# A change to a kernel

A Trainium2 kernel in Tile for eight cores. Each change is traced through the code before it is run; then its result is given, and at the end why.

## The inputs

From the reference program:

~~~python
kernel_name = 'mk_adaln_ffn_d1_seqx_r2_286705'
~~~

The reference program's inputs, by name, type and shape, before any split over the cores:

~~~text
x: bfloat16 [2, 2048, 512]
cond_1024: bfloat16 [2, 512]
L0_cond_Wx: bfloat16 [512, 512]
L0_cond_Wh: bfloat16 [512, 512]
L0_cond_b: bfloat16 [512]
L0_ffn_w1: bfloat16 [2048, 512]
L0_ffn_b1: bfloat16 [2048]
L0_ffn_w2: bfloat16 [512, 2048]
L0_ffn_b2: bfloat16 [512]
~~~

## The kernel

This version passes the check below.

~~~python
import numpy as np
from contextlib import ExitStack
import concourse.bass as bass
import concourse.tile as tile
from concourse import mybir
F32 = mybir.dt.float32
F16 = mybir.dt.float16
BF16 = mybir.dt.bfloat16
ALU = mybir.AluOpType
ACTF = mybir.ActivationFunctionType
AX = mybir.AxisListType
PSUM = bass.MemoryType.PSUM
W = 18
L = 4
S = W + L
TOWN = 256
C = TOWN // L
CC = C + 1
HC = -(-S // L)
PITCH = CC + (CC % 2)
GROUP = [list(range(8))]
def input_shard_spec():
    cores = ("core_a", "core_b", "hbm")
    return {"L0_ffn_w1": (cores, None), "L0_ffn_w2": (cores, None)}
def kernel(tc, ins, outs):
    nc = tc.nc
    x, cond = ins["x"], ins["cond_1024"]
    Wx, Wh, rb = ins["L0_cond_Wx"], ins["L0_cond_Wh"], ins["L0_cond_b"]
    w1, b1, w2, b2 = ins["L0_ffn_w1"], ins["L0_ffn_b1"], ins["L0_ffn_w2"], ins["L0_ffn_b2"]
    out = outs[0]
    es = ExitStack()
    with es:
        P = es.enter_context(tc.sbuf_pool(name="main", bufs=1))
        hp = es.enter_context(tc.sbuf_pool(name="hist", bufs=3))
        wp = es.enter_context(tc.sbuf_pool(name="work", bufs=2))
        flags_np = np.zeros((8, 2), np.float32)
        flags_np[1:, 0] = 1.0
        flags_np[0, 1] = 1.0
        flags_d = nc.inline_tensor(flags_np, name="rank_flags")
        eye_d = nc.inline_tensor(np.eye(128, dtype=np.float32), name="eye_f32")
        pid = nc.sync.partition_id()
        xv = x[:, :, :].rearrange("b (c j) d -> b c (j d)", j=L)
        xo = P.tile([128, L, 512], BF16, name="xo")
        halo = P.tile([2 * HC, L, 512], BF16, name="halo")
        for b in range(2):
            nc.sync.dma_start(
                out=xo[b * C:(b + 1) * C, :, :].rearrange("p j d -> p (j d)"),
                in_=xv[b, bass.ds(pid * C, C), :])
        hoff = nc.s_assert_within(pid * C - HC * (pid > 0), 0, 7 * C)
        for b in range(2):
            nc.sync.dma_start(
                out=halo[b * HC:(b + 1) * HC, :, :].rearrange("p j d -> p (j d)"),
                in_=xv[b, bass.ds(hoff, HC), :])
        flags = P.tile([128, 2], F32, name="flags")
        nc.sync.dma_start(out=flags[:], in_=flags_d[bass.ds(pid, 1), :].broadcast_to([128, 2]))
        wxs = P.tile([128, 4, 512], BF16, name="wxs")
        whs = P.tile([128, 4, 512], BF16, name="whs")
        nc.scalar.dma_start(out=wxs[:], in_=Wx[:, :].rearrange("(k p) h -> p k h", p=128))
        nc.gpsimd.dma_start(out=whs[:], in_=Wh[:, :].rearrange("(k p) h -> p k h", p=128))
        small = P.tile([28, 128], BF16, name="small")
        nc.scalar.dma_start(out=small[0:4, :], in_=rb[:].rearrange("(m p) -> m p", p=128))
        nc.scalar.dma_start(out=small[4:12, :], in_=cond[:, :].rearrange("b (k p) -> (b k) p", p=128))
        nc.scalar.dma_start(out=small[12:28, :], in_=b1[:].rearrange("(m p) -> m p", p=128))
        eye = P.tile([128, 128], F32, name="eye")
        nc.scalar.dma_start(out=eye[:], in_=eye_d[:, :])
        eyeb = P.tile([128, 128], BF16, name="eyeb")
        nc.vector.tensor_copy(eyeb[:], eye[:])
        eyeh = P.tile([128, 128], F16, name="eyeh")
        nc.vector.tensor_copy(eyeh[:], eye[:])
        w1s = P.tile([128, 2, 512], BF16, name="w1s")
        nc.gpsimd.dma_start(out=w1s[:], in_=w1[:, :].rearrange("(h p) d -> p h d", p=128))
        w2s = P.tile([64, 2048], BF16, name="w2s")
        nc.gpsimd.dma_start(out=w2s[:], in_=w2[:, :])
        b2s = P.tile([128, 512], BF16, name="b2s")
        nc.gpsimd.dma_start(out=b2s[:], in_=b2[:].unsqueeze(0).broadcast_to([128, 512]))
        xT = P.tile([128, 4, L, 128], BF16, name="xT")
        xTh = P.tile([128, 4, L, 2 * HC], BF16, name="xTh")
        xw = P.tile([128, 4, L, 2, HC + C], F32, name="xw")
        smT = P.tile([128, 28], F32, name="smT")
        h0T = P.tile([128, 8], BF16, name="h0T")
        zero = P.tile([128, 512], BF16, name="zero")
        nc.vector.memset(zero[:], 0.0)
        hfin = [P.tile([128, L, 4, PITCH], F16, name=f"hfin{b}") for b in range(2)]
        hwarm = [P.tile([128, 4, PITCH], F16, name=f"hwarm{b}") for b in range(2)]
        mxh = P.tile([128, 2 * L], F32, name="mxh")
        msg1 = P.tile([128, 2], F32, name="msg1")
        rn = ExitStack()
        pp = rn.enter_context(tc.psum_pool(name="pro", bufs=1))
        NB = 2
        ps = [[pp.tile([128, 512], F32, name=f"ps{b}{i}") for i in range(NB)] for b in range(2)]
        pt = rn.enter_context(tc.psum_pool(name="ptr", bufs=2))
        px = rn.enter_context(tc.psum_pool(name="pxw", bufs=1))
        tsm = pt.tile([128, 1024], BF16, name="tr")
        nc.tensor.transpose(tsm[:, 0:28], small[:], eyeb[0:28, 0:28])
        nc.vector.tensor_copy(smT[:], tsm[:, 0:28])
        nc.vector.tensor_copy(h0T[:], tsm[:, 4:12])
        for b in range(2):
            for i in range(NB):
                nc.tensor.matmul(ps[b][i][:], lhsT=eyeb[:], rhs=zero[:], start=True, stop=True,
                                 skip_group_check=True)
        def project(j):
            tp = pt.tile([128, 1024], BF16, name="tr")
            for k in range(4):
                nc.tensor.transpose(tp[:, k * 128:(k + 1) * 128], xo[:, j, k * 128:(k + 1) * 128], eyeb[:])
            for k in range(4):
                nc.tensor.transpose(tp[:, 512 + k * 2 * HC:512 + (k + 1) * 2 * HC],
                                    halo[:, j, k * 128:(k + 1) * 128], eyeb[0:2 * HC, 0:2 * HC])
            nc.vector.tensor_copy(xT[:, :, j, :], tp[:, 0:512].rearrange("p (k t) -> p k t", k=4))
            nc.vector.tensor_copy(xTh[:, :, j, :], tp[:, 512:512 + 8 * HC].rearrange("p (k t) -> p k t", k=4))
            po = px.tile([128, 4, 128], F32, name="po")
            ph = px.tile([128, 512], F32, name="ph")
            for m in range(4):
                for k in range(4):
                    nc.tensor.matmul(po[:, m, :], lhsT=wxs[:, k, m * 128:(m + 1) * 128], rhs=xT[:, k, j, :],
                                     start=(k == 0), stop=(k == 3))
            for m in range(4):
                for k in range(4):
                    nc.tensor.matmul(ph[:, m * 2 * HC:(m + 1) * 2 * HC], lhsT=wxs[:, k, m * 128:(m + 1) * 128],
                                     rhs=xTh[:, k, j, :], start=(k == 0), stop=(k == 3))
            for m in range(4):
                nc.vector.tensor_scalar(
                    out=xw[:, m, j, :, HC:], in0=po[:, m, :].rearrange("p (b c) -> p b c", b=2),
                    scalar1=smT[:, m:m + 1], scalar2=None, op0=ALU.add)
                nc.vector.tensor_scalar(
                    out=xw[:, m, j, :, 0:HC],
                    in0=ph[:, m * 2 * HC:(m + 1) * 2 * HC].rearrange("p (b c) -> p b c", b=2),
                    scalar1=smT[:, m:m + 1], scalar2=flags[:, 0:1], op0=ALU.add, op1=ALU.mult)
            if j == 0:
                p0 = px.tile([128, 512], F32, name="ph")
                for m in range(4):
                    for k in range(4):
                        nc.tensor.matmul(p0[:, m * 2:m * 2 + 2], lhsT=whs[:, k, m * 128:(m + 1) * 128],
                                         rhs=h0T[:].rearrange("p (b k) -> p k b", b=2)[:, k, :],
                                         start=(k == 0), stop=(k == 3))
                nc.vector.scalar_tensor_tensor(
                    out=xw[:, :, 0, :, HC], in0=p0[:, 0:8].rearrange("p (m b) -> p m b", m=4),
                    scalar=flags[:, 1:2], in1=xw[:, :, 0, :, HC], op0=ALU.mult, op1=ALU.add)
        def xslice(s, b):
            t = s - S
            j = t % L
            off = (t - j) // L + HC
            return xw[:, :, j, b, off:off + CC]
        hcur = [None, None]
        for s in range(S):
            if s < L:
                project((s - S) % L)
            for b in range(2):
                if s >= W:
                    ho = hfin[b][:, s - W, :, 0:CC]
                elif s == W - 1:
                    ho = hwarm[b][:, :, 0:CC]
                else:
                    ht = hp.tile([128, 4, PITCH], F16, name=f"h{b}")
                    ho = ht[:, :, 0:CC]
                if s == 0:
                    nc.scalar.activation(ho, xslice(s, b), ACTF.Tanh)
                else:
                    pst = ps[b][s % NB]
                    pv = pst[:, 0:4 * CC].rearrange("p (m c) -> p m c", m=4)
                    nc.vector.tensor_copy(pv, xslice(s, b))
                    for m in range(4):
                        for k in range(4):
                            nc.tensor.matmul(pv[:, m, :], lhsT=whs[:, k, m * 128:(m + 1) * 128],
                                             rhs=hcur[b][:, k, :], start=False, stop=(k == 3),
                                             skip_group_check=True)
                    nc.scalar.activation(ho, pv, ACTF.Tanh)
                hcur[b] = ho
                if s >= W:
                    nc.vector.tensor_reduce(mxh[:, (s - W) * 2 + b:(s - W) * 2 + b + 1], hfin[b][:, s - W, :, 1:CC],
                                            AX.XY, ALU.max)
        dv = P.tile([128, 2, 4, C], F32, name="dv")
        for b in range(2):
            nc.vector.tensor_tensor(dv[:, b], hwarm[b][:, :, 1:CC], hfin[b][:, L - 1, :, 0:C], ALU.subtract)
        nc.vector.tensor_reduce(msg1[:, 1:2], dv[:].rearrange("p b m c -> p (b m c)"), AX.X, ALU.max, apply_absolute_value=True)
        nc.vector.tensor_reduce(msg1[:, 0:1], mxh[:], AX.X, ALU.max)
        MS = 1024 + 1024 + 4 + 128
        msg = P.tile([128, MS], BF16, name="msg")
        wall = P.tile([128, 8, MS], BF16, name="wall")
        am = P.tile([128, 4], F32, name="am")
        inv = P.tile([128, 4], F32, name="inv")
        for hh in range(2):
            nc.vector.tensor_reduce(am[:, hh:hh + 1], w1s[:, hh, :], AX.X, ALU.max, apply_absolute_value=True)
        nc.vector.tensor_reduce(am[0:64, 2:3], w2s[:], AX.X, ALU.max, apply_absolute_value=True)
        sw = P.tile([128, 4], F32, name="sw")
        for lo, hi, n in ((0, 2, 128), (2, 3, 64)):
            nc.vector.tensor_scalar(sw[0:n, lo:hi], am[0:n, lo:hi], 1e-8, 1.0 / 127.0, ALU.max, ALU.mult)
            nc.vector.reciprocal(inv[0:n, lo:hi], sw[0:n, lo:hi])
        w1q = P.tile([128, 2, 512], F16, name="w1q")
        for hh in range(2):
            nc.vector.tensor_scalar(w1q[:, hh, :], w1s[:, hh, :], inv[:, hh:hh + 1], 1536.0, ALU.mult, ALU.add)
        w2q = P.tile([64, 2048], F16, name="w2q")
        nc.vector.tensor_scalar(w2q[:], w2s[:], inv[0:64, 2:3], 1536.0, ALU.mult, ALU.add)
        t1 = pt.tile([128, 4, 256], F16, name="tr")
        for hh in range(2):
            for k in range(4):
                nc.tensor.transpose(t1[:, k, hh * 128:(hh + 1) * 128], w1q[:, hh, k * 128:(k + 1) * 128], eyeh[:])
        nc.vector.tensor_scalar(msg[:, 0:1024], t1[:].rearrange("p k f -> p (k f)"), 1536.0, None, ALU.subtract)
        t2 = pt.tile([128, 16, 64], F16, name="tr")
        for fb in range(16):
            nc.tensor.transpose(t2[:, fb, :], w2q[:, fb * 128:(fb + 1) * 128], eyeh[0:64, 0:64])
        nc.vector.tensor_scalar(msg[:, 1024:2048], t2[:].rearrange("p k f -> p (k f)"), 1536.0, None, ALU.subtract)
        nc.vector.tensor_copy(msg[:, 2048:2052].bitcast(F32), sw[:, 0:2])
        t3 = px.tile([128, 64], F32, name="ph")
        nc.tensor.transpose(t3[:], sw[0:64, 2:3].broadcast_to([64, 128]), eye[0:64, 0:64])
        nc.vector.tensor_copy(msg[:, 2052:2180].bitcast(F32), t3[:])
        with tc.collective(replica_groups=GROUP, shared_outs=[wall[:]], sems=1, stream="w") as cc:
            inc = cc.remote_dma_broadcast_einops(wall[:], msg[:], remote_sem=cc.sems[0], repeat="R p f -> S p R f")
            cc.wait_inc(cc.sems[0], inc, acquire=[wall[:]])
        def global_max(msgt, n, pool, name):
            allm = P.tile([128, 8, n], F32, name=f"allm{name}")
            with tc.collective(replica_groups=GROUP, shared_outs=[allm[:]], sems=1, stream=name) as cc:
                inc = cc.remote_dma_broadcast_einops(allm[:], msgt[:], remote_sem=cc.sems[0],
                                                     repeat="R p f -> S p R f")
                cc.wait_inc(cc.sems[0], inc, acquire=[allm[:]])
            red = P.tile([128, n], F32, name=f"red{name}")
            nc.vector.tensor_reduce(red[:], allm[:].rearrange("p r n -> p n r"), AX.X, ALU.max)
            res = P.tile([128, n], F32, name=f"res{name}")
            tp = pool.tile([128, n, 128], F32, name="gm")
            for i in range(n):
                nc.tensor.transpose(tp[:, i, :], red[:, i:i + 1].broadcast_to([128, 128]), eye[:])
            nc.vector.tensor_reduce(res[:], tp[:], AX.X, ALU.max)
            return res
        rn.close()
        fp = es.enter_context(tc.psum_pool(name="ffn", bufs=4, reuse_waits="tile"))
        gp = es.enter_context(tc.psum_pool(name="gmx", bufs=1, reuse_waits="tile"))
        g1 = global_max(msg1, 2, gp, "g1")
        s1 = P.tile([128, 1], F32, name="s1")
        i1 = P.tile([128, 1], F32, name="i1")
        nc.vector.tensor_scalar(s1[:], g1[:, 0:1], 1e-8, 1.0 / 255.0, ALU.max, ALU.mult)
        nc.vector.reciprocal(i1[:], s1[:])
        q1a = P.tile([128, 4, L, 2, C], F16, name="q1a")
        q1 = P.tile([128, 4, L, 2, C], BF16, name="q1")
        for b in range(2):
            for j in range(L):
                nc.vector.tensor_scalar(q1a[:, :, j, b, :], hfin[b][:, j, :, 1:CC], i1[:], 1024.0, ALU.mult, ALU.add)
        for k in range(4):
            nc.vector.tensor_scalar(q1[:, k], q1a[:, k], 1024.0, 1024.0, ALU.max, ALU.subtract)
        MAGIC = 12582912.0
        sw1 = wall[:, :, 2048:2052].bitcast(F32)
        sc1 = P.tile([128, 16], F32, name="sc1")
        nc.vector.tensor_scalar(sc1[:].rearrange("p (r h) -> p r h", r=8), sw1, s1[:], None, ALU.mult)
        bq1 = P.tile([128, 16], F32, name="bq1")
        r1 = P.tile([128, 16], F32, name="r1")
        nc.vector.reciprocal(r1[:], sc1[:])
        nc.vector.tensor_tensor(bq1[:], smT[:, 12:28], r1[:], ALU.mult)
        nc.vector.tensor_scalar(bq1[:], bq1[:], MAGIC, MAGIC, ALU.add, ALU.subtract)
        nc.vector.tensor_tensor(bq1[:], bq1[:], sc1[:], ALU.mult)
        h1 = P.tile([128, 16, 512], F32, name="h1")
        mx2 = P.tile([128, 16], F32, name="mx2")
        for fb in range(16):
            R, hh = fb // 2, fb % 2
            pf = fp.tile([128, 512], F32, name="pf")
            for k in range(4):
                nc.tensor.matmul(pf[:], lhsT=wall[:, R, k * 256 + hh * 128:k * 256 + hh * 128 + 128],
                                 rhs=q1[:, k].rearrange("p j b c -> p (j b c)"), start=(k == 0), stop=(k == 3))
            nc.scalar.activation(h1[:, fb, :], pf[:], ACTF.Relu, bias=bq1[:, fb:fb + 1], scale=sc1[:, fb:fb + 1])
            nc.vector.tensor_reduce(mx2[:, fb:fb + 1], h1[:, fb, :], AX.X, ALU.max)
        msg2 = P.tile([128, 1], F32, name="msg2")
        nc.vector.tensor_reduce(msg2[:], mx2[:], AX.X, ALU.max)
        g2 = global_max(msg2, 1, gp, "g2")
        s2 = P.tile([128, 1], F32, name="s2")
        i2 = P.tile([128, 1], F32, name="i2")
        nc.vector.tensor_scalar(s2[:], g2[:], 1e-8, 1.0 / 255.0, ALU.max, ALU.mult)
        nc.vector.reciprocal(i2[:], s2[:])
        q2 = P.tile([128, 16, 512], BF16, name="q2")
        sc2 = P.tile([128, 512], F32, name="sc2")
        bq2 = P.tile([128, 512], F32, name="bq2")
        xb = P.tile([128, L, 512], F32, name="xb")
        for j in range(L):
            for q in range(4):
                qa = wp.tile([128, 4, 128], F16, name="qa")
                nc.vector.tensor_scalar(qa[:], h1[:, q * 4:q * 4 + 4, j * 128:(j + 1) * 128], i2[:], 1024.0,
                                        ALU.mult, ALU.add)
                nc.vector.tensor_scalar(q2[:, q * 4:q * 4 + 4, j * 128:(j + 1) * 128], qa[:], 1024.0, None, ALU.subtract)
            if j == 0:
                sw2 = wall[:, :, 2052:2180].bitcast(F32)
                nc.gpsimd.tensor_scalar(sc2[:].rearrange("p (r h) -> p r h", r=8), sw2, s2[:], None, ALU.mult)
                r2 = P.tile([128, 512], F32, name="r2")
                nc.vector.reciprocal(r2[:], sc2[:])
                nc.gpsimd.tensor_tensor(bq2[:], b2s[:], r2[:], ALU.mult)
                nc.gpsimd.tensor_scalar(bq2[:], bq2[:], MAGIC, MAGIC, ALU.add, ALU.subtract)
                nc.gpsimd.tensor_tensor(bq2[:], bq2[:], sc2[:], ALU.mult)
                for jj in range(L):
                    nc.gpsimd.tensor_tensor(xb[:, jj, :], xo[:, jj, :], bq2[:], ALU.add)
        gath = P.tile([128, L, 8, 512], BF16, name="gath")
        ob = P.tile([128, L, 512], BF16, name="ob")
        outv = out[:, :, :].rearrange("b (r c j) d -> j b c r d", r=8, j=L)
        for j in range(L):
            po2 = fp.tile([128, 512], F32, name="pf")
            for fb in range(16):
                nc.tensor.matmul(po2[:], lhsT=q2[:, fb, j * 128:(j + 1) * 128],
                                 rhs=wall[:, :, 1024 + fb * 64:1024 + fb * 64 + 64],
                                 start=(fb == 0), stop=(fb == 15))
            ot = wp.tile([128, 512], F32, name="ot")
            nc.vector.tensor_tensor(ot[:], po2[:], sc2[:], ALU.mult)
            nc.vector.tensor_tensor(ob[:, j, :], ot[:], xb[:, j, :], ALU.add)
            with tc.collective(replica_groups=GROUP, shared_outs=[gath[:, j]], sems=1, stream=f"o{j}") as cc:
                inc = cc.remote_dma_broadcast_einops(gath[:, j], ob[:, j, :], remote_sem=cc.sems[0],
                                                     repeat="R p f -> S p R f")
                cc.wait_inc(cc.sems[0], inc, acquire=[gath[:, j]])
            for b in range(2):
                (nc.sync if b == 0 else nc.scalar).dma_start(out=outv[j, b], in_=gath[b * C:(b + 1) * C, j])
~~~

## The check

Each version is built for the chip and then run in the instruction-level simulator with its race detector on. The run must end, and the outputs must be finite and agree with the reference within bounds. A version can fail by a data race, a semaphore race, a deadlock, NaN or inf, wrong values, a read of memory that it has not written, or a refusal by the build. The simulator fills memory that was never written with NaN and refuses most reads of bytes that still belong to an earlier tile. Tile gives a tile its slot at its first write; tiles of one tag take their slots in the order in which the code first writes them, while other ready work may be reordered; a deadlock over slots is found when the kernel is built.

## Change 1, to the kernel above

~~~diff
--- before.py
+++ after.py
@@ -2,7 +2,8 @@
 from contextlib import ExitStack
 import concourse.bass as bass
 import concourse.tile as tile
-from concourse import mybir
+from concourse import libnrt, mybir
+from concourse.replica_groups import get_dma_mask_from_physical
 F32 = mybir.dt.float32
 F16 = mybir.dt.float16
 BF16 = mybir.dt.bfloat16
@@ -22,6 +23,18 @@
 def input_shard_spec():
     cores = ("core_a", "core_b", "hbm")
     return {"L0_ffn_w1": (cores, None), "L0_ffn_w2": (cores, None)}
+def send_to_first(tc, dst, src, stream):
+    with tc.collective(replica_groups=GROUP, shared_outs=[dst], sems=1, stream=stream) as cc:
+        for arm in tc.SwitchCoreId([mybir.EngineType.Pool], n=512):
+            rank = arm.logical % 8
+            phys = lambda n: libnrt.logical_to_physical_core_id(n, arm.node_id_4)
+            first = phys(arm.logical - rank)
+            pa = libnrt.PhysicalAddress.from_phys(first, node_id=arm.node_id_4)
+            masks = [get_dma_mask_from_physical(phys(arm.logical - rank + r), first) for r in range(8)]
+            cc.remote_dma(dst[:, rank, :], src, remote_sem=cc.sems[0], pid=pa.pnc, routing_id=pa.rid,
+                          dma_engine_mask=masks[rank])
+            if rank == 0:
+                cc.wait_inc(cc.sems[0], sum(bin(m).count("1") for m in masks), acquire=[dst])
 def kernel(tc, ins, outs):
     nc = tc.nc
     x, cond = ins["x"], ins["cond_1024"]
@@ -283,6 +296,7 @@
                 for jj in range(L):
                     nc.gpsimd.tensor_tensor(xb[:, jj, :], xo[:, jj, :], bq2[:], ALU.add)
         gath = P.tile([128, L, 8, 512], BF16, name="gath")
+        nc.gpsimd.memset(gath[:], 0.0)
         ob = P.tile([128, L, 512], BF16, name="ob")
         outv = out[:, :, :].rearrange("b (r c j) d -> j b c r d", r=8, j=L)
         for j in range(L):
@@ -294,9 +308,6 @@
             ot = wp.tile([128, 512], F32, name="ot")
             nc.vector.tensor_tensor(ot[:], po2[:], sc2[:], ALU.mult)
             nc.vector.tensor_tensor(ob[:, j, :], ot[:], xb[:, j, :], ALU.add)
-            with tc.collective(replica_groups=GROUP, shared_outs=[gath[:, j]], sems=1, stream=f"o{j}") as cc:
-                inc = cc.remote_dma_broadcast_einops(gath[:, j], ob[:, j, :], remote_sem=cc.sems[0],
-                                                     repeat="R p f -> S p R f")
-                cc.wait_inc(cc.sems[0], inc, acquire=[gath[:, j]])
+            send_to_first(tc, gath[:, j], ob[:, j, :], f"o{j}")
             for b in range(2):
                 (nc.sync if b == 0 else nc.scalar).dma_start(out=outv[j, b], in_=gath[b * C:(b + 1) * C, j])
~~~

### Trace

1. The diff, hunk by hunk.
 - Imports: `libnrt` and `get_dma_mask_from_physical`. Host-side names only.
 - New `send_to_first`: one collective per call with one semaphore, a Pool-only `SwitchCoreId`, a `remote_dma` into `dst[:, rank, :]` on core `first`, and a `wait_inc` only where `rank == 0`.
 - New `nc.gpsimd.memset(gath[:], 0.0)` over all of `gath`, [128, 4, 8, 512] BF16.
 - In the last loop, the broadcast and the wait on every core are replaced by `send_to_first(tc, gath[:, j], ob[:, j, :], f"o{j}")`. The two output DMAs are unchanged. No pool, tag, PSUM bank or tile size changes.

2. Shapes of the new transfer. `gath[:, j]` is [128, 8, 512], so `dst[:, rank, :]` is [128, 512] BF16. `ob[:, j, :]` is [128, 512] BF16. Rank 0 writes row 0, rank 3 writes row 3 and rank 7 writes row 7, all on the first core. The old pattern `"R p f -> S p R f"` put sender R at row R too. The placement on the first core is therefore the same and its rows are disjoint. This closes on the index `rank`.

3. Who is the first core? With `GROUP = [list(range(8))]` and `rank = arm.logical % 8`, logical 0 gives rank 0 and logical 5 gives rank 5. `arm.logical - rank` is 0 for all eight. `phys(0)` is one physical core, and `pa.pnc`, `pa.rid` name it. Every arm targets that core, the sender's own core included when rank is 0.

4. Semaphore arithmetic. For each j the first core receives eight transfers, and sender r uses `masks[r]`. The wait is for `sum(bin(m).count("1") for m in masks)`.
 - Does the sum use the same masks as the senders? Sender 3 computes `masks[3]` from `phys(0 + 3)` and `first`; the first core computes entry 3 from the same pair. They agree.
 - Each participating engine is taken to post one increment, so the total is the sum of the mask bits. The Trainium skill's page on DMA bandwidth and descriptors says that only the full count means that the data landed. Waiting for the whole sum from eight senders meets that, because no smaller value can release it.
 - How `remote_dma` turns a mask into increments lies in lines that are left out. Nothing printed contradicts the sum.

5. Could increments of j=0 satisfy the wait of j=1? Each call opens its own collective with `sems=1` and a stream `o0`, `o1`, `o2` or `o3`. The first core waits for the complete sum for each j, so nothing from j=0 is left in flight when its wait passes. On ranks 1 to 7 no transfer arrives and no wait exists, so their semaphores keep their value and nothing hangs there.

6. Does the memset collide with arriving data? The memset writes all 128 partitions and 4 * 8 * 512 * 2 = 32768 bytes per partition on Pool. Remote rows land later in `gath[:, j]`. The slice is declared in `shared_outs=[dst]`, and the memset precedes the first collective on `gath` in the code, so the collective's claim on `dst` depends on it. A collective's ready signals are what its peers wait for. The printed `with tc.collective(...)` still encloses the remote write, so the first core's readiness follows its memset. The handshake code is left out. No unordered pair is visible.

7. Is the memset legal for its engine? `gath` is SBUF, and GpSimd may write SBUF. Its neighbours on Pool are the `xb` adds before it and the collective arms after it. The adds write `xb` and read `xo`, `bq2`; neither overlaps `gath`. Pool instructions do not order the eight Q7 cores against each other, but no Pool compute instruction reads `gath`. Closed.

8. Source lifetime. `ob[:, j, :]` is written once for each j by VectorE and never overwritten; `ob` has its own slot in `main` with bufs=1. A late send of j=0 still reads j=0 data while j=1 writes `ob[:, 1]`. `ot` rotates over two slots but is no source of a transfer. Closed.

9. The removed waits. The old block gave every core a `cc.wait_inc(..., acquire=[gath[:, j]])`, covering the arrival of eight rows. Now only rank 0 has one. On the first core, the output DMAs read `gath[0:64, j]` and `gath[64:128, j]` behind that acquire. Its `out` gets all eight row blocks, and with `outv` as before, those values are right.

10. The same lines on rank 1. Which writes reach rank 1's `gath`?
 - The memset gives zeros for all j and all R.
 - Its own `remote_dma` goes to `first`, not to itself, so even row 1 of its own `gath` stays zero.
 - No other sender targets rank 1.
 For j=0, `out=outv[0, 0], in_=gath[0:64, 0]` then sends 64 * 8 * 512 zeros, and `outv[0, 1]` likewise. For j=2 and j=3 the result is the same. After the loop rank 1's whole `out` is zero. Ranks 2 to 7 match it.

11. Is that output guarded by rank anywhere? The loop `for b in range(2): (nc.sync if b == 0 else nc.scalar).dma_start(out=outv[j, b], ...)` is outside the switch and runs on all eight cores. `outv` spans r=8, so every core writes a full result. Before the change every core's full result was right; now seven are all zero. The memory is written, so there is no read of unwritten bytes and no NaN. The values are finite and wrong.

12. Could the check look only at the first core? `input_shard_spec` describes only the two weights, and no printed line declares the output to live on one core. The comparison code is left out. If it reads only core 0, step 9 gives a right result. If it reads each core's `out`, ranks 1 to 7 fail by the full size of the result, which contains `x` itself through `xb`.

13. Weighing. Transfer, count, semaphore, memset order and source lifetime show no fault. The one fault that the printed lines show is that seven of eight cores store zeros over a full output, on every schedule. It comes with no race or hang before it. The forecast is wrong values, with the reservation that a comparison of the first core alone would let the version pass.

Verdict before the run: it gives wrong values (chance of passing: 35 in 100).

### Result

The version passed the check.

## Why change 1 passed

A near version deadlocked:

~~~text
concourse.bass_interp.DeadlockException: Deadlock detected!
 Core 0 deadlocked waiting for Sem104 (collective_3_88), sem=96 is_ge 128 in instruction I-12102
 Core 0 deadlocked waiting for Sem104 (collective_3_88), sem=96 is_ge 128 in instruction I-12099
~~~

From that version to this one:

~~~diff
--- before.py
+++ after.py
@@ -31,9 +31,9 @@
             first = phys(arm.logical - rank)
             pa = libnrt.PhysicalAddress.from_phys(first, node_id=arm.node_id_4)
-            mask = get_dma_mask_from_physical(phys(arm.logical), first)
+            masks = [get_dma_mask_from_physical(phys(arm.logical - rank + r), first) for r in range(8)]
             cc.remote_dma(dst[:, rank, :], src, remote_sem=cc.sems[0], pid=pa.pnc, routing_id=pa.rid,
-                          dma_engine_mask=mask)
+                          dma_engine_mask=masks[rank])
             if rank == 0:
-                cc.wait_inc(cc.sems[0], 8 * bin(mask).count("1"), acquire=[dst])
+                cc.wait_inc(cc.sems[0], sum(bin(m).count("1") for m in masks), acquire=[dst])
 def kernel(tc, ins, outs):
     nc = tc.nc
~~~

The easiest place to break was the count that core 0 expects. Eight senders write into its `dst`, each with its own `masks[rank]`, and the masks need not hold equally many bits.

The near version announced `8 * bin(mask).count("1")`, with `mask` computed for core 0 sending to itself. The message gives 128, so that mask has 16 bits, but the semaphore stopped at 96. The two blocked instructions are likely the sync and scalar output DMAs that read `gath`.

The passing version builds the mask of every sender r and announces `sum(bin(m).count("1") for m in masks)`. The sends use the same list, so announced and arriving counts agree. From 96, the seven other masks hold 80 bits together. So at least some of them hold fewer than 16; why is not printed.

The rule comes from the code and the message: the announced total must equal what the senders really add. Here `cc.wait_inc` itself executes nothing and only declares the count; the output DMAs after the join wait for the largest count over the arms, and the join pads the arms that announce less. So ranks 1 to 7 do not hang.

These ranks store zeros, yet the run passed. Likely only the first core's output is compared; the message does not say.

On a chip. No chip run of this version is shown, and a pass in the simulator leaves that open.

The trace in hindsight. Step 13 went wrong by resting the verdict on steps 10 and 11. That ranks 1 to 7 store zeros through `dma_start(out=outv[j, b], ...)` follows from the code. That this fails was assumed. Step 12 raised the question whether only the first core is read and left it open; step 13 then ranked the fault as the result. The printed name `send_to_first`, and a wait announced only under `if rank == 0:`, pointed to a result needed on one core, though they do not prove it.

Step 4 reached the line that decides the near version, but treated `cc.wait_inc` as a wait by the first core. It only declares a count, and the output DMAs wait. Step 5 repeats this error where it lets the first core wait for the sum for each j: the output DMAs of that j are held. Step 5 is false in saying that ranks 1 to 7 keep their semaphore value with no wait: the join pads their count and the later DMAs wait for the padded total. Its conclusion that they do not hang stands.

To carry over. When several cores send to one with `dma_engine_mask`, add up the bits of each sender's own mask and compare the sum with the announced count; do not multiply one core's mask by the number of senders.
